# A change to a kernel

A Trainium2 kernel in raw Bass. Each change is traced through the code before it is run; then its result is given, and at the end why.

## The inputs

From the reference program:

~~~python
kernel_name = 'mk_flamingo_gated_d1_seqx_r8_f64d92'
~~~

The reference program's inputs, by name, type and shape:

~~~text
x: float32 [32, 128, 128]
itok_S_0_31: int32 [128]
ctx_1024: float32 [32, 128, 128]
g_xattn: float32 [1]
g_ffn: float32 [1]
L0_ffn_router_W: float32 [128, 15]
L0_ffn_router_b: float32 [15]
L0_ffn_sW1: float32 [128, 128]
L0_ffn_sb1: float32 [128]
L0_ffn_sW2: float32 [128, 128]
L0_ffn_sb2: float32 [128]
L0_ffn_eW1: float32 [15, 128, 128]
L0_ffn_eb1: float32 [15, 128]
L0_ffn_eW2: float32 [15, 128, 128]
L0_ffn_eb2: float32 [15, 128]
~~~

## The kernel

This version passes the check below.

~~~python
import numpy as np
import concourse.bass as bass
from concourse import mybir
from contextlib import ExitStack
F32 = mybir.dt.float32
F32R = mybir.dt.float32r
I32 = mybir.dt.int32
ALU = mybir.AluOpType
ACT = mybir.ActivationFunctionType
AX = mybir.AxisListType
EPS = 1e-5
TOPK = 3
def count(chunk, per, plus=0):
    k, r = chunk
    return k * (2 * per) + (r * per + plus)
def count_slot(chunk, per):
    k, r = chunk
    return k * per + ((r // 2 + 1) * per)
def held(eng, name, value):
    if isinstance(value, int):
        return value
    reg = eng.alloc_register(name)
    eng.reg_mov(reg, value)
    return reg
def before(chunk, n=1):
    return (chunk[0], chunk[1] - n)
def after(chunk):
    return (chunk[0], chunk[1] + 1)
def gated_moe_block(nc, x, itok, ctx_w, g_xattn, g_ffn, router_W, router_b, sW1, sb1, sW2, sb2,
                    eW1, eb1, eW2, eb2, out):
    NB, S, D = x.shape
    NMAT = ctx_w.shape[0]
    E = router_W.shape[1]
    NE = E + 1
    Q = 4
    TI = 4
    CS = Q * TI
    C = CS * NB
    NCHUNK = S // CS
    P = 128
    H = sW1.shape[1]
    assert D == P and H == P and NB == 32 and NCHUNK % 2 == 0
    NZ = 4
    NT = 8
    LAG = 5
    A_USUAL = dict(N1=0, T1=3, XT=3, CR=5, AX=6, S2=7, RS=9, NM=10, N2=10)
    B_USUAL = dict(T2=0, H2=0, LO=1, RT=2, SH=3, EX=3, CH=4, T3=7, CG=7)
    TY, YC, AY = 6, LAG - 1, 7
    def plan(c, last=NCHUNK):
        one, two = after(c), after(after(c))
        return [(one, B_USUAL)] * (last > 1) + [(two, A_USUAL)] * (last > 2)
    CTX_LOADS = 4
    CTX_PE, CTX_ACT, CTX_DVE = 6, 4, 2
    HALF = (NCHUNK - 2) * TI // 2
    CG = 4
    GROUP = [range(0, 2), range(2, 6), range(6, 10), range(10, 15)]
    PADK = TOPK + 5
    EW = E + 5
    DVE_LO = [1, 6, 10, 15]
    POOL_LO = [u for u in range(NE) if u not in DVE_LO]
    def lo_count(chunk, u, mine):
        return count(chunk, len(mine), len([v for v in mine if v <= u]))
    ctx = ExitStack()
    with ctx:
        def sb(name, shape, dt=F32):
            return ctx.enter_context(nc.sbuf_tensor(name, shape, dt))
        def ps(name, shape):
            return ctx.enter_context(nc.psum_tensor(name, shape, F32))
        def sem(name):
            return ctx.enter_context(nc.semaphore(name))
        scratch = nc.dram_tensor("gates_scratch", (NCHUNK, E, C), F32, kind="Internal").ap()
        ident = sb("ident", [P, P])
        ctxT = sb("ctxT", [P, NMAT, P])
        W1h, W1l = sb("W1h", [P, NE, H], F32R), sb("W1l", [P, NE, H], F32R)
        W2h, W2l = sb("W2h", [P, NE, D], F32R), sb("W2l", [P, NE, D], F32R)
        W2n = sb("W2n", [P, NE, D])
        rWs = sb("rWs", [P, 2, NE], F32R)
        rW = sb("rW", [P, NE])
        rb = sb("rb", [P, E])
        idx_raw, idx_neg, idx = sb("idx_raw", [1, S], I32), sb("idx_neg", [1, S], I32), sb("idx", [1, S], I32)
        gates_in, tg = sb("gates_in", [P, 2]), sb("tg", [P, 2])
        b1rows, b2rows, offrows = sb("b1rows", [NE, H]), sb("b2rows", [NE, D]), sb("offrows", [NE, D])
        b1T, nb1T, offT = sb("b1T", [P, NE]), sb("nb1T", [P, NE]), sb("offT", [P, NE])
        NTILE = NCHUNK * TI
        xs = sb("xs", [P, NTILE, D])
        xn = sb("xn", [P, TI, D])
        xn2 = sb("xn2", [P, TI, D])
        xnT = sb("xnT", [P, TI, P])
        Wg = [sb(f"Wg{p}", [P, CS, P]) for p in range(2)]
        x2h = [sb(f"x2h{p}", [P, C], F32R) for p in range(2)]
        x2l = [sb(f"x2l{p}", [P, C], F32R) for p in range(2)]
        stats1, mv1 = sb("stats1", [P, NTILE, 6]), sb("mv1", [P, NTILE, 2])
        veps1, rstd1, nmr1 = sb("veps1", [P, NTILE]), sb("rstd1", [P, NTILE]), sb("nmr1", [P, NTILE])
        stats2, mv2 = sb("stats2", [P, TI, 6]), sb("mv2", [P, TI, 2])
        veps2, rstd2, nmr2 = sb("veps2", [P, TI]), sb("rstd2", [P, TI]), sb("nmr2", [P, TI])
        mhalf = sb("mhalf", [P, NTILE])
        lg = sb("lg", [P, TI, E])
        ex = sb("ex", [P, TI, E])
        mx, sm, rs = sb("mx", [P, TI]), sb("sm", [P, TI]), sb("rs", [P, TI])
        pr = sb("pr", [P, TI, EW])
        rest = sb("rest", [P, TI, EW])
        top = sb("top", [P, TI, 8])
        cw = sb("cw", [P, TI, NE])
        cwT = [sb(f"cwT{p}", [NE, C]) for p in range(2)]
        cwB = sb("cwB", [P, E, C])
        tall = sb("t", [P, NT, C])
        t = [tall[:, n, :] for n in range(NT)]
        th = [sb(f"th{n}", [P, C], F32R) for n in range(NT)]
        tl = [sb(f"tl{n}", [P, C], F32R) for n in range(NT)]
        ysb = sb("ysb", [P, C])
        ob = [sb(f"ob{p}", [P, TI, D]) for p in range(2)]
        early = cwB[:, :, :].rearrange("p e c -> p (e c)")
        ctxn = early[:, 0:NMAT * P].rearrange("p (m d) -> p m d", m=NMAT)
        xnT0 = tall[:, :, :].rearrange("p n c -> p (n c)")[:, 0:TI * Q * P].rearrange("p (i q t) -> p i q t", i=TI, q=Q)
        W1n = early[:, NMAT * P:NMAT * P + NE * H].rearrange("p (e h) -> p e h", e=NE)
        z = [ps(f"z{n}", [P, C]) for n in range(NZ)]
        y = ps("y", [P, C])
        tp = ps("tp", [P, C])
        att = ps("att", [P, C])
        misc = ps("misc", [P, C])
        s_idx, s_gate, s_bias, s_w1, s_w2, s_rw = (sem(n) for n in
            ("idx_loaded", "g_loaded", "bias_loaded", "W1_loaded", "W2_loaded", "router_loaded"))
        s_ctx = [sem(f"ctx_loaded{n}") for n in range(CTX_LOADS)]
        s_x = [sem("x_first_loaded"), sem("x_second_loaded"), sem("x_rest_loaded")]
        s_wg = [sem(f"gathered{p}") for p in range(2)]
        s_scr = sem("gates_written")
        s_cwb = [sem(f"gates_spread{g}") for g in range(CG)]
        s_out = [sem(f"out_stored{p}") for p in range(2)]
        s_ident, s_idv, s_idxok, s_rwpad, s_tg = (sem(n) for n in
            ("ident_made", "idx_step", "idx_ready", "router_padded", "tanh_ready"))
        s_ctp, s_ctA, s_ctD = sem("ctx_transposed"), sem("ctx_copied_scalar"), sem("ctx_copied_vector")
        s_b1T, s_b1c, s_off, s_offc, s_offT, s_offr = (sem(n) for n in
            ("b1_transposed", "b1_copied", "off_summed", "off_copied", "off_transposed", "off_ready"))
        s_whi, s_wlo, s_w2lo, s_wrest = (sem(n) for n in ("W_hi_made", "W1_lo_made", "W2_lo_made", "rW_split"))
        s_zero = sem("zeros_set")
        s_fill, s_mh = sem("fillers_set"), sem("minus_half_set")
        s_bn, s_ag, s_ve, s_rs1, s_nm1, s_xn = (sem(n) for n in
            ("ln1_stats", "ln1_meanvar", "ln1_var_eps", "ln1_rstd", "ln1_shift", "ln1_done"))
        s_bn2, s_ag2, s_ve2, s_rs2, s_nm2, s_xn2 = (sem(n) for n in
            ("ln2_stats", "ln2_meanvar", "ln2_var_eps", "ln2_rstd", "ln2_shift", "ln2_done"))
        s_t1, s_e1, s_att, s_x1, s_t2, s_x2h, s_x2l = (sem(n) for n in
            ("xn_transposed", "xnT_copied", "att_done", "x1_ready", "xn2_transposed", "x2_hi", "x2_lo"))
        s_lg, s_lb, s_mx, s_sub, s_exp, s_sm, s_rc, s_pr, s_top, s_low, s_mr, s_cw = (sem(n) for n in
            ("logits", "logits_biased", "logit_max", "logits_shifted", "exps", "exp_sum", "exp_sum_inv",
             "probs", "top8", "top3", "top_removed", "gates"))
        s_t3, s_cwT = sem("gates_transposed"), sem("gatesT_copied")
        s_z, s_a, s_hi, s_loP, s_loD, s_h2 = (sem(n) for n in
            ("z_done", "t_ready", "t_hi", "t_lo_pool", "t_lo_vector", "y_added"))
        s_y, s_ys, s_t4, s_fin = (sem(n) for n in ("y_done", "y_copied", "y_transposed", "out_ready"))
        block = ctx.enter_context(nc.Block())
        LOOPS = (NCHUNK - 4) // 2
        TAIL = [(LOOPS, 1), (LOOPS, 2), (LOOPS, 3)]
        def load_x(eng, c0, c1, loaded, quarters=range(Q)):
            for q in quarters:
                rows = x.rearrange("b (c q i) d -> q b c (i d)", q=Q, i=TI)[q, :, c0:c1, :]
                eng.dma_start(xs[32 * q:32 * q + 32, c0 * TI:c1 * TI, :].rearrange("p (c i) d -> p c (i d)", i=TI),
                              rows).then_inc(loaded, 16)
        @block.sync
        def _(sp):
            def matrices_of(c):
                k, r = c
                return nc.values_load_multi_w_load_instructions(
                    idx[0:1, bass.ds(k * (2 * CS) + r * CS, CS)], engines=(sp.engine,), min_val=0, max_val=NMAT - 1,
                    skip_runtime_bounds_check_because="brought into range on the chip")[1]
            def gather(c, at, own=range(CS)):
                k, r = c
                if r >= 3 and own[0] == 0:
                    sp.wait_ge(s_att, count(before(c, 2), 1, 1))
                if r == 1:
                    sp.wait_ge(s_ctA, NMAT // TI // 2)
                    sp.wait_ge(s_ctD, NMAT // TI // 2)
                for n in own:
                    sp.dma_start(Wg[r % 2][:, n, :],
                                 ctxT[:, bass.ds(at[n], 1), :].rearrange("p a o -> p (a o)"))\
                      .then_inc(s_wg[r % 2], 16)
            def write_gates(c):
                k, r = c
                sp.wait_ge(s_cwT, count(c, 1, 1))
                sp.dma_start(scratch[bass.ds(k * 2 + r, 1), :, :].rearrange("a e c -> (a e) c"),
                             cwT[r % 2][0:E, :]).then_inc(s_scr, 16)
            def spread_gates(c, groups=range(CG)):
                k, r = c
                if groups[0] == 0:
                    written = held(sp, f"written{r}", count(c, 16, 16))
                used = [held(sp, f"used{r}_{g}", count(before(c), NE, GROUP[g][-1] + 2)) if r >= 1 else 0
                        for g in groups]
                if r == 0:
                    sp.wait_ge(s_wlo, 2)
                    sp.wait_ge(s_ctp, NMAT // TI)
                if groups[0] == 0:
                    sp.wait_ge(s_scr, written)
                for g, u in zip(groups, used):
                    es = GROUP[g]
                    if r >= 1:
                        sp.wait_ge(s_a, u)
                    src = scratch[bass.ds(k * 2 + r, 1), es[0]:es[-1] + 1, :].rearrange("a e c -> (a e c)")
                    sp.dma_start(cwB[:, es[0]:es[-1] + 1, :].rearrange("p e c -> p (e c)"),
                                 src.partition_broadcast(P)).then_inc(s_cwb[g], 16)
            def store(c):
                k, r = c
                sp.wait_ge(s_fin, count(c, 1, 1))
                for q in range(Q):
                    rows = out[:, bass.ds(k * (2 * CS) + (r * CS + TI * q), TI), :]
                    sp.dma_start(rows.rearrange("b i d -> b (i d)"),
                                 ob[r % 2][32 * q:32 * q + 32, :, :].rearrange("p i d -> p (i d)"))\
                      .then_inc(s_out[r % 2], 16)
            load_x(sp, 0, 1, s_x[0], range(0, 2))
            per = NMAT // CTX_LOADS
            for n in range(CTX_LOADS):
                sp.dma_start(ctxn[:, n * per:(n + 1) * per, :],
                             ctx_w[n * per:(n + 1) * per].rearrange("m o d -> o m d")).then_inc(s_ctx[n], 16)
            sp.dma_start(b1rows[0:E, :], eb1).then_inc(s_bias, 16)
            sp.dma_start(b1rows[E:NE, :], sb1.rearrange("(a n) -> a n", a=1)).then_inc(s_bias, 16)
            sp.dma_start(b2rows[0:E, :], eb2).then_inc(s_bias, 16)
            sp.dma_start(b2rows[E:NE, :], sb2.rearrange("(a n) -> a n", a=1)).then_inc(s_bias, 16)
            sp.dma_start(rW[:, 0:E], router_W).then_inc(s_rw, 16)
            sp.dma_start(rb[:, :], router_b.partition_broadcast(P)).then_inc(s_rw, 16)
            sp.dma_start(W1n[:, 0, :], sW1).then_inc(s_w1, 16)
            sp.dma_start(W1n[:, 1:NE, :], eW1.rearrange("e d h -> d e h")).then_inc(s_w1, 16)
            load_x(sp, 1, 2, s_x[1])
            load_x(sp, 2, NCHUNK, s_x[2])
            sp.dma_start(W2n[:, 0, :], sW2).then_inc(s_w2, 16)
            sp.dma_start(W2n[:, 1:NE, :], eW2.rearrange("e h d -> h e d")).then_inc(s_w2, 16)
            sp.wait_ge(s_idxok, 1)
            gather((0, 1), matrices_of((0, 1)))
            at = matrices_of((0, 2))
            write_gates((0, 0))
            spread_gates((0, 0))
            gather((0, 2), at)
            def beside(c, left=NCHUNK):
                if left > 3:
                    at = matrices_of(after(after(after(c))))
                    gather(after(after(after(c))), at, range(0, CS // 2))
                if c[1] > 0:
                    store(before(c))
                if left > 1:
                    write_gates(after(c))
                    spread_gates(after(c), range(0, CG - 1))
                if left > 3:
                    gather(after(after(after(c))), at, range(CS // 2, CS))
                if left > 1:
                    spread_gates(after(c), range(CG - 1, CG))
            beside((0, 0))
            with sp.Fori(0, LOOPS) as k:
                for r in (1, 2):
                    beside((k, r))
            for n, c in enumerate(TAIL[:-1]):
                beside(c, len(TAIL) - n)
            store(before(TAIL[-1]))
            store(TAIL[-1])
            for p in range(2):
                sp.wait_ge(s_out[p], 16 * Q * (NCHUNK // 2))
        @block.gpsimd
        def _(pool):
            pool.memset(ident[:, :], 0.0).then_inc(s_ident, 1)
            pool.wait_ge(s_ident, 1)
            pool.affine_select(out=ident[:, :], in_=ident[:, :], compare_op=ALU.not_equal, fill=1.0,
                               base=0, pattern=[[-1, P]], channel_multiplier=1).then_inc(s_ident, 1)
            pool.memset(cw[:, :, E:NE], 1.0).then_inc(s_fill, 1)
            pool.memset(pr[:, :, E:EW], -1.0).then_inc(s_fill, 1)
            pool.memset(mhalf[:, :], -0.5).then_inc(s_mh, 1)
            pool.memset(xnT0[:, :, :, :], 0.0).then_inc(s_zero, 1)
            pool.wait_ge(s_mh, 1)
            def rsqrt(veps, rstd, ve, rsd, turn):
                pool.wait_ge(ve, turn)
                pool.tensor_tensor(rstd, veps, mhalf[:, 0:veps.shape[-1]], ALU.pow).then_inc(rsd, 1)
            rsqrt(veps1[:, 0:TI], rstd1[:, 0:TI], s_ve, s_rs1, 1)
            rsqrt(veps1[:, TI:2 * TI], rstd1[:, TI:2 * TI], s_ve, s_rs1, 2)
            rsqrt(veps2[:, :], rstd2[:, :], s_ve2, s_rs2, 1)
            rsqrt(veps1[:, 2 * TI:2 * TI + HALF], rstd1[:, 2 * TI:2 * TI + HALF], s_ve, s_rs1, 3)
            half = NE // 2
            for m in range(2):
                pool.wait_ge(s_whi, m + 3)
                sl = slice(m * half, (m + 1) * half)
                pool.tensor_tensor(W2l[:, sl, :], W2n[:, sl, :], W2h[:, sl, :].bitcast(F32),
                                   ALU.subtract).then_inc(s_w2lo, 1)
            rsqrt(veps2[:, :], rstd2[:, :], s_ve2, s_rs2, 2)
            rsqrt(veps1[:, 2 * TI + HALF:NTILE], rstd1[:, 2 * TI + HALF:NTILE], s_ve, s_rs1, 4)
            def experts(c, todo):
                for u in range(NE):
                    for f, at in todo:
                        if at.get("RS") == u:
                            rsqrt(veps2[:, :], rstd2[:, :], s_ve2, s_rs2, count(f, 1, 1))
                    if u not in POOL_LO:
                        continue
                    n = u % NT
                    pool.wait_ge(s_hi, count(c, NE, u + 1))
                    if c[1] > 0 or u >= NT:
                        pool.wait_ge(s_h2, count(c, NE, u + 1 - NT))
                    pool.tensor_tensor(tl[n][:, :], t[n], th[n][:, :].bitcast(F32),
                                       ALU.subtract).then_inc(s_loP, 1)
            experts((0, 0), plan((0, 0)))
            with pool.Fori(0, LOOPS) as k:
                for r in (1, 2):
                    experts((k, r), plan((k, r)))
            for n, c in enumerate(TAIL):
                experts(c, plan(c, len(TAIL) - n))
        @block.tensor
        def _(pe):
            def product(ps_out, wh, wl, xh, xl, start, stop, inc=None):
                nc.tensor.matmul(ps_out, wh, xh, start=start, stop=False)
                nc.tensor.matmul(ps_out, wh, xl, start=False, stop=False)
                return nc.tensor.matmul(ps_out, wl, xh, start=False, stop=stop)
            def transpose_xn(c):
                if c[1] > 1:
                    pe.wait_ge(s_x2h, count(c, 1))
                    pe.wait_ge(s_x2l, count(c, 1))
                elif c[1] == 1:
                    pe.wait_ge(s_e1, 1)
                pe.wait_ge(s_xn, count(c, 2, 2))
                for i in range(TI):
                    mm = nc.tensor.transpose(tp[:, i * P:(i + 1) * P], xn[:, i, :], ident[:, :])
                mm.then_inc(s_t1, 1)
            def cross(c):
                pe.wait_ge(s_e1, count(c, 1, 1))
                if c[1] % 2:
                    pe.wait_ge(s_wg[1], count_slot(c, 16 * CS))
                else:
                    pe.wait_ge(s_wg[0], count_slot(before(c, 2), 16 * CS))
                pe.wait_ge(s_x1, count(c, 1))
                if c[1] > 1:
                    pe.wait_ge(s_cwT, count(before(c), 1))
                for i in range(TI):
                    for q in range(Q):
                        mm = nc.tensor.matmul(att[32 * q:32 * q + 32, i * D:(i + 1) * D],
                                              xnT[:, i, 32 * q:32 * q + 32], Wg[c[1] % 2][:, TI * q + i, :],
                                              start=True, stop=True)
                mm.then_inc(s_att, 1)
            def cross_first():
                pe.wait_ge(s_e1, 1)
                pe.wait_ge(s_ctA, NMAT // TI // 2)
                pe.wait_ge(s_ctD, NMAT // TI // 2)
                for i in range(TI):
                    for q in range(Q):
                        mm = nc.tensor.matmul(att[:, i * D:(i + 1) * D], xnT0[:, i, q, :],
                                              ctxT[:, bass.ds(at[TI * q + i], 1), :].rearrange("p a o -> p (a o)"),
                                              start=q == 0, stop=q == Q - 1)
                mm.then_inc(s_att, 1)
            def transpose_xn2(c):
                if c[1] == 0:
                    pe.wait_ge(s_e1, 2)
                if c[1] == 1:
                    pe.wait_ge(s_cwT, 1)
                pe.wait_ge(s_xn2, count(c, 2, 2))
                for i in range(TI):
                    mm = nc.tensor.transpose(tp[:, i * P:(i + 1) * P], xn2[:, i, :], ident[:, :])
                mm.then_inc(s_t2, 1)
            def router(c):
                p = c[1] % 2
                pe.wait_ge(s_x2h, count(c, 1, 1))
                pe.wait_ge(s_x2l, count(c, 1, 1))
                if c[1] == 0:
                    pe.wait_ge(s_wrest, 2)
                if c[1] > 2:
                    pe.wait_ge(s_fin, count(before(c, 2), 1))
                for i in range(TI):
                    sl = slice(i * P, (i + 1) * P)
                    nc.tensor.matmul(misc[:, i * 2 * NE:(i + 1) * 2 * NE], x2h[p][:, sl],
                                     rWs[:, :, :].rearrange("p h e -> p (h e)"), start=True, stop=False)
                    mm = nc.tensor.matmul(misc[:, i * 2 * NE:i * 2 * NE + NE], x2l[p][:, sl], rWs[:, 0, :],
                                          start=False, stop=True)
                mm.then_inc(s_lg, 1)
            def transpose_gates(c, more=True):
                pe.wait_ge(s_cw, count(c, 1, 1))
                bank = att if c[1] > 0 else tp
                if more and c[1] > 0:
                    pe.wait_ge(s_x1, count(c, 1, 2))
                for i in range(TI):
                    mm = nc.tensor.transpose(bank[0:NE, i * P:(i + 1) * P], cw[:, i, :], ident[:, :])
                mm.then_inc(s_t3, 1)
            def first(c, u):
                p = c[1] % 2
                if u == 0:
                    pe.wait_ge(s_x2l, count(c, 1, 1))
                if c[1] == 0 and u == NZ - 1:
                    pe.wait_ge(s_offr, 1)
                if c[1] > 0 or u >= NZ:
                    pe.wait_ge(s_a, count(c, NE, u + 1 - NZ))
                product(z[u % NZ][:, :], W1h[:, u, :], W1l[:, u, :], x2h[p][:, :], x2l[p][:, :],
                        True, True).then_inc(s_z, 1)
            def second(c, u):
                n = u % NT
                if u == 0 and c[1] > 0:
                    pe.wait_ge(s_ys, count(c, 1))
                pe.wait_ge(s_hi, count(c, NE, u + 1))
                if u in POOL_LO:
                    pe.wait_ge(s_loP, lo_count(c, u, POOL_LO))
                else:
                    pe.wait_ge(s_loD, lo_count(c, u, DVE_LO))
                product(y[:, :], W2h[:, u, :], W2l[:, u, :], th[n][:, :], tl[n][:, :],
                        u == 0, False).then_inc(s_h2, 1)
            def finish_y(c):
                nc.tensor.matmul(y[:, :], offrows[:, :], cwT[c[1] % 2][:, :], start=False, stop=True)\
                  .then_inc(s_y, 1)
            def transpose_y(c, logits_of):
                pe.wait_ge(s_ys, count(c, 1, 1))
                pe.wait_ge(s_lb, count(logits_of, 2, 2))
                for i in range(TI):
                    mm = nc.tensor.transpose(misc[:, i * P:(i + 1) * P], ysb[:, i * P:(i + 1) * P], ident[:, :])
                mm.then_inc(s_t4, 1)
            def transpose_ctx(m):
                pe.wait_ge(s_ctx[m * CTX_LOADS * TI // NMAT], 16)
                if m >= NZ:
                    pe.wait_ge(s_ctD if m % 2 else s_ctA, (m - NZ) // 2 + 1)
                for i in range(TI):
                    mm = nc.tensor.transpose(z[m % NZ][:, i * P:(i + 1) * P], ctxn[:, m * TI + i, :], ident[:, :])
                mm.then_inc(s_ctp, 1)
            pe.wait_ge(s_ident, 2)
            for m in range(CTX_PE):
                transpose_ctx(m)
            transpose_xn((0, 0))
            for m in range(CTX_PE, NMAT // TI):
                transpose_ctx(m)
            pe.wait_ge(s_bias, 64)
            nc.tensor.transpose(misc[:, 0:NE], b1rows[:, :], ident[0:NE, 0:NE]).then_inc(s_b1T, 1)
            pe.wait_ge(s_idxok, 1)
            at = nc.values_load_multi_w_load_instructions(
                idx[0:1, 0:CS], engines=(pe.engine,), min_val=0, max_val=NMAT - 1,
                skip_runtime_bounds_check_because="brought into range on the chip")[1]
            cross_first()
            def offsets(es):
                for e in es:
                    mm = nc.tensor.matmul(z[NZ - 1][:, e:e + 1], W2n[:, (e + 1) % NE, :], b1T[:, e:e + 1],
                                          start=True, stop=True)
                return mm
            pe.wait_ge(s_w2, 32)
            pe.wait_ge(s_b1c, 2)
            transpose_xn((0, 1))
            offsets(range(0, NE // 2))
            transpose_xn2((0, 0))
            offsets(range(NE // 2, NE)).then_inc(s_off, 1)
            router((0, 0))
            pe.wait_ge(s_offc, 1)
            nc.tensor.transpose(z[NZ - 1][0:NE, 0:P], offT[:, :], ident[:, :]).then_inc(s_offT, 1)
            cross((0, 1))
            transpose_gates((0, 0))
            pe.wait_ge(s_wlo, 2)
            def experts(c, todo, left=NCHUNK):
                for u in range(NE):
                    first(c, u)
                    if u == LAG - 1 and c[1] == 0:
                        pe.wait_ge(s_w2lo, 2)
                    if u >= LAG:
                        second(c, u - LAG)
                    elif c[1] > 0:
                        second(before(c), NE + u - LAG)
                    if u == LAG - 1 and c[1] > 0:
                        finish_y(before(c))
                    for f, at in todo:
                        if at.get("T1") == u:
                            transpose_xn(f)
                        if at.get("CR") == u:
                            cross(f)
                        if at.get("T2") == u:
                            transpose_xn2(f)
                        if at.get("RT") == u:
                            router(f)
                        if at.get("T3") == u:
                            transpose_gates(f, left > 2)
                    if u == TY and c[1] > 0:
                        transpose_y(before(c), after(c) if left > 1 else c)
            experts((0, 0), plan((0, 0)))
            with pe.Fori(0, LOOPS) as k:
                for r in (1, 2):
                    experts((k, r), plan((k, r)))
            for n, c in enumerate(TAIL):
                experts(c, plan(c, len(TAIL) - n), len(TAIL) - n)
            for u in range(NE - LAG, NE):
                second(c, u)
            finish_y(c)
            transpose_y(c, c)
        @block.scalar
        def _(act):
            act.dma_start(idx_raw[:, :], itok.rearrange("(a n) -> a n", a=1)).then_inc(s_idx, 16)
            load_x(act, 0, 1, s_x[0], range(2, Q))
            act.dma_start(gates_in[:, 0:1], g_xattn.partition_broadcast(P)).then_inc(s_gate, 16)
            act.dma_start(gates_in[:, 1:2], g_ffn.partition_broadcast(P)).then_inc(s_gate, 16)
            def norm(c, i0, dst, rstd, nmr, done, dyn):
                k, r = c
                for i in (i0, i0 + 1):
                    at = bass.ds(k * (2 * TI) + (r * TI + i), 1)
                    own = at if dyn else slice(i, i + 1)
                    last = nc.scalar.activation(dst[:, i, :], xs[:, at, :].rearrange("p a d -> p (a d)"),
                                                ACT.Identity, bias=nmr[:, own], scale=rstd[:, own])
                last.then_inc(done, 1)
            def norm1(c, i0):
                norm(c, i0, xn, rstd1, nmr1, s_xn, True)
            def norm2(c, i0):
                norm(c, i0, xn2, rstd2, nmr2, s_xn2, False)
            def copy_xnT(c):
                act.wait_ge(s_t1, count(c, 1, 1))
                if c[1] > 1:
                    act.wait_ge(s_att, count(c, 1))
                nc.scalar.activation(xnT[:, :, :].rearrange("p i t -> p (i t)"), tp[:, :], ACT.Copy).then_inc(s_e1, 1)
            def hi_x2(c):
                act.wait_ge(s_t2, count(c, 1, 1))
                if c[1] > 1:
                    act.wait_ge(s_z, count(before(c), NE))
                nc.scalar.activation(x2h[c[1] % 2][:, :], tp[:, :], ACT.Copy).then_inc(s_x2h, 1)
            def exps(c):
                act.wait_ge(s_sub, count(c, 1, 1))
                nc.scalar.activation(ex[:, :, :].rearrange("p i e -> p (i e)"),
                                     lg[:, :, :].rearrange("p i e -> p (i e)"), ACT.Exp).then_inc(s_exp, 1)
            def copy_gates(c):
                act.wait_ge(s_t3, count(c, 1, 1))
                if c[1] > 1:
                    act.wait_ge(s_y, count(before(c), 1))
                    act.wait_ge(s_scr, count(before(c), 16))
                nc.scalar.activation(cwT[c[1] % 2][:, :], (att if c[1] > 0 else tp)[0:NE, :], ACT.Copy).then_inc(s_cwT, 1)
            def copy_y(c):
                act.wait_ge(s_y, count(c, 1, 1))
                if c[1] > 0:
                    act.wait_ge(s_t4, count(c, 1))
                nc.scalar.activation(ysb[:, :], y[:, :], ACT.Copy).then_inc(s_ys, 1)
            def experts(c, todo):
                for u in range(NE):
                    n = u % NT
                    for f, at in todo:
                        if at.get("N1") == u:
                            act.wait_ge(s_t1, count(f, 1))
                        if at.get("N2") == u:
                            act.wait_ge(s_nm2, count(f, 1, 1))
                            act.wait_ge(s_t2, count(f, 1))
                    act.wait_ge(s_a, count(c, NE, u + 1))
                    if c[1] > 0 or u >= NT:
                        act.wait_ge(s_h2, count(c, NE, u + 1 - NT))
                    nc.scalar.activation(th[n][:, :], t[n], ACT.Copy).then_inc(s_hi, 1)
                    for f, at in todo:
                        for half in range(2):
                            if at.get("N1") == u - half:
                                norm1(f, 2 * half)
                            if at.get("N2") == u - half:
                                norm2(f, 2 * half)
                        if at.get("XT") == u:
                            copy_xnT(f)
                        if at.get("H2") == u:
                            hi_x2(f)
                        if at.get("EX") == u:
                            exps(f)
                        if at.get("CG") == u:
                            copy_gates(f)
                    if u == YC and c[1] > 0:
                        copy_y(before(c))
            def copy_ctx(m):
                act.wait_ge(s_ctp, m + 1)
                nc.scalar.activation(ctxT[:, m * TI:(m + 1) * TI, :].rearrange("p m o -> p (m o)"), z[m % NZ][:, :],
                                     ACT.Copy).then_inc(s_ctA, 1)
            def hi_weights(raw, hi, loaded):
                half = NE // 2
                act.wait_ge(loaded, 32)
                for m in range(2):
                    sl = slice(m * half, (m + 1) * half)
                    nc.scalar.activation(hi[:, sl, :].rearrange("p e h -> p (e h)"),
                                         raw[:, sl, :].rearrange("p e h -> p (e h)"), ACT.Copy).then_inc(s_whi, 1)
            for m in range(0, CTX_ACT, 2):
                copy_ctx(m)
            act.wait_ge(s_nm1, 1)
            norm1((0, 0), 0)
            norm1((0, 0), 2)
            for m in range(CTX_ACT, NMAT // TI, 2):
                copy_ctx(m)
            act.wait_ge(s_t1, 1)
            act.wait_ge(s_zero, 1)
            for q in range(Q):
                own = slice(32 * q, 32 * q + 32)
                last = nc.scalar.activation(xnT0[:, :, q, own], tp[:, :].rearrange("p (i t) -> p i t", i=TI)[:, :, own],
                                            ACT.Copy)
            last.then_inc(s_e1, 1)
            act.wait_ge(s_gate, 32)
            nc.scalar.activation(tg[:, :], gates_in[:, :], ACT.Tanh).then_inc(s_tg, 1)
            hi_weights(W1n, W1h, s_w1)
            act.wait_ge(s_nm1, 2)
            act.wait_ge(s_t1, 1)
            norm1((0, 1), 0)
            norm1((0, 1), 2)
            copy_xnT((0, 1))
            act.wait_ge(s_nm2, 1)
            norm2((0, 0), 0)
            norm2((0, 0), 2)
            hi_x2((0, 0))
            hi_weights(W2n, W2h, s_w2)
            exps((0, 0))
            copy_gates((0, 0))
            act.wait_ge(s_nm2, 2)
            act.wait_ge(s_t2, 1)
            norm2((0, 1), 0)
            norm2((0, 1), 2)
            act.wait_ge(s_nm1, 3)
            experts((0, 0), plan((0, 0)))
            act.wait_ge(s_nm1, 4)
            with act.Fori(0, LOOPS) as k:
                for r in (1, 2):
                    experts((k, r), plan((k, r)))
            for n, c in enumerate(TAIL):
                experts(c, plan(c, len(TAIL) - n))
            copy_y(c)
        @block.vector
        def _(dve):
            def means(stats, mv, veps, first, n, bn, ag, ve, turn, filled=False):
                if filled:
                    dve.wait_ge(s_fill, 2)
                dve.wait_ge(bn, turn)
                for i in range(first, first + n):
                    last = nc.vector.bn_aggr(mv[:, i, :], stats[:, i, :])
                last.then_inc(ag, 1)
                dve.wait_ge(ag, turn)
                nc.vector.tensor_scalar_add(veps[:, first:first + n], mv[:, first:first + n, 1], EPS).then_inc(ve, 1)
            def shifts(mv, rstd, nmr, first, n, rsd, nm, turn):
                dve.wait_ge(rsd, turn)
                nc.vector.scalar_tensor_tensor(nmr[:, first:first + n], mv[:, first:first + n, 0], -1.0,
                                               rstd[:, first:first + n], ALU.mult, ALU.mult).then_inc(nm, 1)
            def stats1_of(first, n, turn):
                dve.wait_ge(s_x[min(turn, 3) - 1], 16 * Q)
                for i in range(first, first + n):
                    bn = nc.vector.bn_stats(stats1[:, i, :], xs[:, i, :])
                bn.then_inc(s_bn, 1)
            def x_of(c, i=0, n=TI):
                k, r = c
                return xs[:, bass.ds(k * (2 * TI) + (r * TI + i), n), :].rearrange("p i d -> p (i d)")
            def add_cross(c):
                dve.wait_ge(s_att, count(c, 1, 1))
                if c[1] > 0:
                    dve.wait_ge(s_xn, count(c, 2, 2))
                nc.vector.scalar_tensor_tensor(x_of(c), att[:, :], tg[:, 0:1], x_of(c), ALU.mult, ALU.add)\
                  .then_inc(s_x1, 1)
            def stats2_of(c, i0):
                for i in (i0, i0 + 1):
                    last = nc.vector.bn_stats(stats2[:, i, :], x_of(c, i, 1))
                last.then_inc(s_bn2, 1)
            def lo_x2(c):
                p = c[1] % 2
                dve.wait_ge(s_x2h, count(c, 1, 1))
                nc.vector.tensor_tensor(x2l[p][:, :], tp[:, :], x2h[p][:, :].bitcast(F32),
                                        ALU.subtract).then_inc(s_x2l, 1)
            def over_experts(a):
                return a[:, :].unsqueeze(2).to_broadcast([P, TI, E])
            def shift_logits(c):
                dve.wait_ge(s_lg, count(c, 1, 1))
                if c[1] > 0:
                    dve.wait_ge(s_exp, count(c, 1))
                parts = misc[:, 0:TI * 2 * NE].rearrange("p (i h e) -> p i h e", i=TI, h=2)
                nc.vector.tensor_tensor(lg[:, :, :], parts[:, :, 0, 0:E],
                                        rb[:, :].unsqueeze(1).to_broadcast([P, TI, E]), ALU.add).then_inc(s_lb, 1)
                dve.wait_ge(s_lb, count(c, 2, 1))
                nc.vector.tensor_tensor(lg[:, :, :], lg[:, :, :], parts[:, :, 1, 0:E], ALU.add).then_inc(s_lb, 1)
                dve.wait_ge(s_lb, count(c, 2, 2))
                nc.vector.reduce_max(mx[:, :], lg[:, :, :], AX.X).then_inc(s_mx, 1)
                dve.wait_ge(s_mx, count(c, 1, 1))
                nc.vector.tensor_tensor(lg[:, :, :], lg[:, :, :], over_experts(mx), ALU.subtract).then_inc(s_sub, 1)
            def choose(c):
                dve.wait_ge(s_exp, count(c, 1, 1))
                nc.vector.reduce_sum(sm[:, :], ex[:, :, :], AX.X).then_inc(s_sm, 1)
                dve.wait_ge(s_sm, count(c, 1, 1))
                nc.vector.reciprocal(rs[:, :], sm[:, :]).then_inc(s_rc, 1)
                dve.wait_ge(s_rc, count(c, 1, 1))
                nc.vector.tensor_tensor(pr[:, :, 0:E], ex[:, :, :], over_experts(rs), ALU.mult).then_inc(s_pr, 1)
                dve.wait_ge(s_fill, 2)
                dve.wait_ge(s_pr, count(c, 1, 1))
                for i in range(TI):
                    last = nc.vector.max(top[:, i, :], pr[:, i, 0:E])
                last.then_inc(s_top, 1)
                dve.wait_ge(s_top, count(c, 1, 1))
                nc.vector.memset(top[:, :, TOPK:8], -1.0).then_inc(s_low, 1)
                dve.wait_ge(s_fill, 2)
                dve.wait_ge(s_low, count(c, 1, 1))
                for i in range(TI):
                    last = nc.vector.match_replace(rest[:, i, :], top[:, i, :], pr[:, i, :], 0.0)
                last.then_inc(s_mr, 1)
                dve.wait_ge(s_mr, count(c, 1, 1))
                if c[1] > 0:
                    dve.wait_ge(s_t3, count(c, 1))
                nc.vector.tensor_tensor(cw[:, :, 0:E], pr[:, :, 0:E], rest[:, :, 0:E], ALU.subtract).then_inc(s_cw, 1)
            def add_y(c):
                k, r = c
                p = r % 2
                dve.wait_ge(s_t4, count(c, 1, 1))
                if r >= 2:
                    dve.wait_ge(s_out[p], count_slot(before(c, 2), 16 * Q))
                nc.vector.scalar_tensor_tensor(ob[p][:, :, :].rearrange("p i d -> p (i d)"), misc[:, :], tg[:, 1:2],
                                               x_of(c), ALU.mult, ALU.add).then_inc(s_fin, 1)
            def scale(c, u):
                n = u % NT
                k, r = c
                dve.wait_ge(s_z, count(c, NE, u + 1))
                if r > 0 or u >= NT:
                    v = (u - NT) % NE
                    of = c if u >= NT else before(c)
                    dve.wait_ge(s_hi, count(c, NE, u + 1 - NT))
                    if v in POOL_LO:
                        dve.wait_ge(s_loP, lo_count(of, v, POOL_LO))
                    else:
                        dve.wait_ge(s_loD, lo_count(of, v, DVE_LO))
                if u == 0:
                    nc.vector.tensor_scalar(t[n], z[u % NZ][:, :], nb1T[:, 0:1], None, ALU.max).then_inc(s_a, 1)
                    return
                for g, es in enumerate(GROUP):
                    if es[0] == u - 1:
                        dve.wait_ge(s_cwb[g], count(c, 16, 16))
                nc.vector.scalar_tensor_tensor(t[n], z[u % NZ][:, :], nb1T[:, u:u + 1],
                                               cwB[:, u - 1, :], ALU.max, ALU.mult).then_inc(s_a, 1)
            def low(c, u):
                n = u % NT
                dve.wait_ge(s_hi, count(c, NE, u + 1))
                if c[1] > 0 or u >= NT:
                    dve.wait_ge(s_h2, count(c, NE, u + 1 - NT))
                nc.vector.tensor_tensor(tl[n][:, :], t[n], th[n][:, :].bitcast(F32),
                                        ALU.subtract).then_inc(s_loD, 1)
            def aggregate2(c, turn):
                dve.wait_ge(s_fill, 2)
                dve.wait_ge(s_bn2, turn)
                for i in range(TI):
                    last = nc.vector.bn_aggr(mv2[:, i, :], stats2[:, i, :])
                last.then_inc(s_ag2, 1)
                dve.wait_ge(s_ag2, count(c, 1, 1))
                nc.vector.tensor_scalar_add(veps2[:, :], mv2[:, :, 1], EPS).then_inc(s_ve2, 1)
            def experts(c, todo):
                turn = 0
                for u in range(NE):
                    for f, at in todo:
                        if at.get("S2") == u:
                            turn = held(dve, f"ln2_turn{f[1]}", count(f, 2, 2))
                            if at["AX"] < u:
                                dve.wait_ge(s_x1, count(f, 1, 1))
                    scale(c, u)
                    if u - 1 in DVE_LO:
                        low(c, u - 1)
                    if u == 2 and c[1] == 0:
                        shifts(mv1, rstd1, nmr1, 2 * TI + HALF, HALF, s_rs1, s_nm1, 4)
                    for f, at in todo:
                        if at.get("AX") == u:
                            add_cross(f)
                            if at["S2"] == u:
                                dve.wait_ge(s_x1, count(f, 1, 1))
                        if at.get("S2") == u:
                            stats2_of(f, 0)
                        if at.get("S2") == u - 1:
                            stats2_of(f, 2)
                            aggregate2(f, turn)
                        if at.get("NM") == u:
                            shifts(mv2, rstd2, nmr2, 0, TI, s_rs2, s_nm2, count(f, 1, 1))
                        if at.get("LO") == u:
                            lo_x2(f)
                        if at.get("SH") == u:
                            shift_logits(f)
                        if at.get("CH") == u:
                            choose(f)
                    if u == AY and c[1] > 0:
                        add_y(before(c))
                if NE - 1 in DVE_LO:
                    low(c, NE - 1)
            dve.wait_ge(s_idx, 16)
            nc.vector.tensor_scalar(idx_neg[:, :], idx_raw[:, :], 0.0, float(NMAT), ALU.is_lt, ALU.mult).then_inc(s_idv, 1)
            dve.wait_ge(s_idv, 1)
            nc.vector.tensor_tensor(idx_raw[:, :], idx_raw[:, :], idx_neg[:, :], ALU.add).then_inc(s_idv, 1)
            dve.wait_ge(s_idv, 2)
            nc.vector.tensor_scalar(idx[:, :], idx_raw[:, :], 0.0, float(NMAT - 1), ALU.max, ALU.min).then_inc(s_idxok, 1)
            def copy_ctx(m):
                dve.wait_ge(s_ctp, m + 1)
                nc.vector.tensor_copy(ctxT[:, m * TI:(m + 1) * TI, :].rearrange("p m o -> p (m o)"), z[m % NZ][:, :])\
                  .then_inc(s_ctD, 1)
            stats1_of(0, TI, 1)
            means(stats1, mv1, veps1, 0, TI, s_bn, s_ag, s_ve, 1)
            for m in range(1, CTX_DVE, 2):
                copy_ctx(m)
            shifts(mv1, rstd1, nmr1, 0, TI, s_rs1, s_nm1, 1)
            for m in range(CTX_DVE + 1, NMAT // TI, 2):
                copy_ctx(m)
            nc.vector.memset(rW[:, E:NE], 0.0).then_inc(s_rwpad, 1)
            dve.wait_ge(s_rwpad, 1)
            dve.wait_ge(s_rw, 32)
            nc.vector.tensor_copy(rWs[:, 0, :], rW[:, :]).then_inc(s_wrest, 1)
            dve.wait_ge(s_wrest, 1)
            nc.vector.tensor_tensor(rWs[:, 1, :], rW[:, :], rWs[:, 0, :].bitcast(F32), ALU.subtract).then_inc(s_wrest, 1)
            dve.wait_ge(s_b1T, 1)
            nc.vector.tensor_copy(b1T[:, :], misc[:, 0:NE]).then_inc(s_b1c, 1)
            nc.vector.tensor_scalar(nb1T[:, 0:1], misc[:, E:NE], -1.0, None, ALU.mult)
            nc.vector.tensor_scalar(nb1T[:, 1:NE], misc[:, 0:E], -1.0, None, ALU.mult).then_inc(s_b1c, 1)
            stats1_of(TI, TI, 2)
            means(stats1, mv1, veps1, TI, TI, s_bn, s_ag, s_ve, 2)
            half = NE // 2
            for m in range(2):
                dve.wait_ge(s_whi, m + 1)
                sl = slice(m * half, (m + 1) * half)
                nc.vector.tensor_tensor(W1l[:, sl, :], W1n[:, sl, :], W1h[:, sl, :].bitcast(F32),
                                        ALU.subtract).then_inc(s_wlo, 1)
            shifts(mv1, rstd1, nmr1, TI, TI, s_rs1, s_nm1, 2)
            dve.wait_ge(s_tg, 1)
            dve.wait_ge(s_xn, 2)
            add_cross((0, 0))
            dve.wait_ge(s_x1, 1)
            stats2_of((0, 0), 0)
            stats2_of((0, 0), 2)
            aggregate2((0, 0), 2)
            shifts(mv2, rstd2, nmr2, 0, TI, s_rs2, s_nm2, 1)
            stats1_of(2 * TI, HALF, 3)
            means(stats1, mv1, veps1, 2 * TI, HALF, s_bn, s_ag, s_ve, 3)
            lo_x2((0, 0))
            shifts(mv1, rstd1, nmr1, 2 * TI, HALF, s_rs1, s_nm1, 3)
            dve.wait_ge(s_fill, 2)
            dve.wait_ge(s_off, 1)
            nc.vector.tensor_copy(offT[:, :], z[NZ - 1][:, 0:NE]).then_inc(s_offc, 1)
            shift_logits((0, 0))
            dve.wait_ge(s_offT, 1)
            nc.vector.tensor_tensor(offrows[:, :], z[NZ - 1][0:NE, 0:P], b2rows[:, :], ALU.add).then_inc(s_offr, 1)
            choose((0, 0))
            add_cross((0, 1))
            dve.wait_ge(s_x1, 2)
            stats2_of((0, 1), 0)
            stats2_of((0, 1), 2)
            aggregate2((0, 1), 4)
            stats1_of(2 * TI + HALF, HALF, 4)
            shifts(mv2, rstd2, nmr2, 0, TI, s_rs2, s_nm2, 2)
            means(stats1, mv1, veps1, 2 * TI + HALF, HALF, s_bn, s_ag, s_ve, 4)
            experts((0, 0), plan((0, 0)))
            with dve.Fori(0, LOOPS) as k:
                for r in (1, 2):
                    experts((k, r), plan((k, r)))
            for n, c in enumerate(TAIL):
                experts(c, plan(c, len(TAIL) - n))
            add_y(c)
_INS = ['x', 'itok_S_0_31', 'ctx_1024', 'g_xattn', 'g_ffn', 'L0_ffn_router_W', 'L0_ffn_router_b', 'L0_ffn_sW1',
        'L0_ffn_sb1', 'L0_ffn_sW2', 'L0_ffn_sb2', 'L0_ffn_eW1', 'L0_ffn_eb1', 'L0_ffn_eW2', 'L0_ffn_eb2']
def kernel(**inputs):
    import numpy as _np
    import concourse.bacc as _bacc
    from concourse import mybir as _mybir
    from concourse.bass_utils import run_bass_kernel_spmd as _run
    nc = _bacc.Bacc("TRN2", target_bir_lowering=False, num_devices=1)
    arrays, args = {}, []
    for name in _INS:
        a = _np.ascontiguousarray(inputs[name])
        arrays[f"in_{name}"] = a
        args.append(nc.dram_tensor(f"in_{name}", a.shape, _mybir.dt.from_np(a.dtype), kind="ExternalInput").ap())
    x = arrays["in_x"]
    out = nc.dram_tensor("out_dram", x.shape, _mybir.dt.from_np(x.dtype), kind="ExternalOutput").ap()
    gated_moe_block(nc, *args, out)
    r = _run(nc, [arrays], core_ids=[0])
    return r.results[0]["out_dram"]
~~~

## The check

Each version is built for the chip and then run in the instruction-level simulator with its race detector on. The run must end, and the outputs must be finite and agree with the reference within bounds. A version can fail by a data race, a semaphore race, a deadlock, NaN or inf, wrong values, a read of memory that it has not written, or a refusal by the build. The simulator fills memory that was never written with NaN and refuses most reads of bytes that still belong to an earlier tile. The race detector takes semaphore waits and drains, with what follows from them, as order. Queue order serves between TensorE's matmuls and transposes, except in the row-tile case below; on another engine it does not order a compute instruction's write after an earlier compute instruction's read, whatever the distance. It also counts as data races, when nothing orders them, two engines on one PSUM bank and 32-partition quadrant, reads included; two matmuls from different row tiles of one tiling mode into one bank and quadrant; and two Pool instructions in which different Q7 cores both read or both write the same 16 partitions, the cores being counted from each operand's start partition. A wait on an engine's compute instruction covers its earlier compute instructions. Most reads of SBUF or PSUM bytes last written under another tensor's name are refused, padding included.

## Change 1, to the kernel above

~~~diff
--- before.py
+++ after.py
@@ -45,10 +45,11 @@
     LAG = 5
     A_USUAL = dict(N1=0, T1=3, XT=3, CR=5, AX=6, S2=7, RS=9, NM=10, N2=10)
     B_USUAL = dict(T2=0, H2=0, LO=1, RT=2, SH=3, EX=3, CH=4, T3=7, CG=7)
+    B_FIRST = dict(T2=2, H2=0, LO=0, RT=3, SH=0, EX=0, CH=1, T3=5, CG=5)
     TY, YC, AY = 6, LAG - 1, 7
     def plan(c, last=NCHUNK):
         one, two = after(c), after(after(c))
-        return [(one, B_USUAL)] * (last > 1) + [(two, A_USUAL)] * (last > 2)
+        return [(one, B_USUAL if c[1] > 0 else B_FIRST)] * (last > 1) + [(two, A_USUAL)] * (last > 2)
     CTX_LOADS = 4
     CTX_PE, CTX_ACT, CTX_DVE = 6, 4, 2
     HALF = (NCHUNK - 2) * TI // 2
@@ -218,9 +219,9 @@
             sp.dma_start(W1n[:, 0, :], sW1).then_inc(s_w1, 16)
             sp.dma_start(W1n[:, 1:NE, :], eW1.rearrange("e d h -> d e h")).then_inc(s_w1, 16)
             load_x(sp, 1, 2, s_x[1])
-            load_x(sp, 2, NCHUNK, s_x[2])
             sp.dma_start(W2n[:, 0, :], sW2).then_inc(s_w2, 16)
             sp.dma_start(W2n[:, 1:NE, :], eW2.rearrange("e h d -> h e d")).then_inc(s_w2, 16)
+            load_x(sp, 2, NCHUNK, s_x[2])
             sp.wait_ge(s_idxok, 1)
             gather((0, 1), matrices_of((0, 1)))
             at = matrices_of((0, 2))
@@ -266,14 +267,15 @@
                 pool.tensor_tensor(rstd, veps, mhalf[:, 0:veps.shape[-1]], ALU.pow).then_inc(rsd, 1)
             rsqrt(veps1[:, 0:TI], rstd1[:, 0:TI], s_ve, s_rs1, 1)
             rsqrt(veps1[:, TI:2 * TI], rstd1[:, TI:2 * TI], s_ve, s_rs1, 2)
-            rsqrt(veps2[:, :], rstd2[:, :], s_ve2, s_rs2, 1)
-            rsqrt(veps1[:, 2 * TI:2 * TI + HALF], rstd1[:, 2 * TI:2 * TI + HALF], s_ve, s_rs1, 3)
-            half = NE // 2
-            for m in range(2):
+            def lo_w2(m):
+                sl = slice(m * NE // 2, (m + 1) * NE // 2)
                 pool.wait_ge(s_whi, m + 3)
-                sl = slice(m * half, (m + 1) * half)
                 pool.tensor_tensor(W2l[:, sl, :], W2n[:, sl, :], W2h[:, sl, :].bitcast(F32),
                                    ALU.subtract).then_inc(s_w2lo, 1)
+            lo_w2(0)
+            rsqrt(veps2[:, :], rstd2[:, :], s_ve2, s_rs2, 1)
+            lo_w2(1)
+            rsqrt(veps1[:, 2 * TI:2 * TI + HALF], rstd1[:, 2 * TI:2 * TI + HALF], s_ve, s_rs1, 3)
             rsqrt(veps2[:, :], rstd2[:, :], s_ve2, s_rs2, 2)
             rsqrt(veps1[:, 2 * TI + HALF:NTILE], rstd1[:, 2 * TI + HALF:NTILE], s_ve, s_rs1, 4)
             def experts(c, todo):
@@ -425,10 +427,9 @@
                 return mm
             pe.wait_ge(s_w2, 32)
             pe.wait_ge(s_b1c, 2)
+            offsets(range(NE)).then_inc(s_off, 1)
             transpose_xn((0, 1))
-            offsets(range(0, NE // 2))
             transpose_xn2((0, 0))
-            offsets(range(NE // 2, NE)).then_inc(s_off, 1)
             router((0, 0))
             pe.wait_ge(s_offc, 1)
             nc.tensor.transpose(z[NZ - 1][0:NE, 0:P], offT[:, :], ident[:, :]).then_inc(s_offT, 1)
@@ -569,6 +570,7 @@
             act.wait_ge(s_gate, 32)
             nc.scalar.activation(tg[:, :], gates_in[:, :], ACT.Tanh).then_inc(s_tg, 1)
             hi_weights(W1n, W1h, s_w1)
+            hi_weights(W2n, W2h, s_w2)
             act.wait_ge(s_nm1, 2)
             act.wait_ge(s_t1, 1)
             norm1((0, 1), 0)
@@ -578,7 +580,6 @@
             norm2((0, 0), 0)
             norm2((0, 0), 2)
             hi_x2((0, 0))
-            hi_weights(W2n, W2h, s_w2)
             exps((0, 0))
             copy_gates((0, 0))
             act.wait_ge(s_nm2, 2)
@@ -777,12 +778,12 @@
             nc.vector.tensor_scalar(nb1T[:, 1:NE], misc[:, 0:E], -1.0, None, ALU.mult).then_inc(s_b1c, 1)
             stats1_of(TI, TI, 2)
             means(stats1, mv1, veps1, TI, TI, s_bn, s_ag, s_ve, 2)
-            half = NE // 2
-            for m in range(2):
+            def lo_w1(m):
                 dve.wait_ge(s_whi, m + 1)
-                sl = slice(m * half, (m + 1) * half)
+                sl = slice(m * NE // 2, (m + 1) * NE // 2)
                 nc.vector.tensor_tensor(W1l[:, sl, :], W1n[:, sl, :], W1h[:, sl, :].bitcast(F32),
                                         ALU.subtract).then_inc(s_wlo, 1)
+            lo_w1(0)
             shifts(mv1, rstd1, nmr1, TI, TI, s_rs1, s_nm1, 2)
             dve.wait_ge(s_tg, 1)
             dve.wait_ge(s_xn, 2)
@@ -792,13 +793,13 @@
             stats2_of((0, 0), 2)
             aggregate2((0, 0), 2)
             shifts(mv2, rstd2, nmr2, 0, TI, s_rs2, s_nm2, 1)
+            dve.wait_ge(s_off, 1)
+            nc.vector.tensor_copy(offT[:, :], z[NZ - 1][:, 0:NE]).then_inc(s_offc, 1)
+            lo_w1(1)
             stats1_of(2 * TI, HALF, 3)
             means(stats1, mv1, veps1, 2 * TI, HALF, s_bn, s_ag, s_ve, 3)
             lo_x2((0, 0))
-            shifts(mv1, rstd1, nmr1, 2 * TI, HALF, s_rs1, s_nm1, 3)
             dve.wait_ge(s_fill, 2)
-            dve.wait_ge(s_off, 1)
-            nc.vector.tensor_copy(offT[:, :], z[NZ - 1][:, 0:NE]).then_inc(s_offc, 1)
             shift_logits((0, 0))
             dve.wait_ge(s_offT, 1)
             nc.vector.tensor_tensor(offrows[:, :], z[NZ - 1][0:NE, 0:P], b2rows[:, :], ALU.add).then_inc(s_offr, 1)
@@ -808,8 +809,9 @@
             stats2_of((0, 1), 0)
             stats2_of((0, 1), 2)
             aggregate2((0, 1), 4)
+            shifts(mv1, rstd1, nmr1, 2 * TI, HALF, s_rs1, s_nm1, 3)
+            shifts(mv2, rstd2, nmr2, 0, TI, s_rs2, s_nm2, 2)
             stats1_of(2 * TI + HALF, HALF, 4)
-            shifts(mv2, rstd2, nmr2, 0, TI, s_rs2, s_nm2, 2)
             means(stats1, mv1, veps1, 2 * TI + HALF, HALF, s_bn, s_ag, s_ve, 4)
             experts((0, 0), plan((0, 0)))
             with dve.Fori(0, LOOPS) as k:
~~~

### Trace

1. The diff, hunk by hunk.
 - A new dict `B_FIRST` moves the slots of the "one" chunk: T2=2, H2=0, LO=0, RT=3, SH=0, EX=0, CH=1, T3=5, CG=5. `plan` uses it when `c[1] == 0`, which is only `c=(0,0)`. Touches banks `tp`, `misc`, `att` and semaphores `s_t2`, `s_x2h`, `s_x2l`, `s_lg`, `s_sub`, `s_exp`, `s_cw`, `s_t3`, `s_cwT`.
 - SP: the `W2n` loads go before `load_x(sp, 2, NCHUNK, ...)` (`s_w2`, `s_x[2]`).
 - Pool: `lo_w2(m)` halves are interleaved with `rsqrt` (`s_whi`, `s_w2lo`, `s_rs2`, `s_rs1`).
 - PE: all `offsets` go before `transpose_xn((0, 1))` (`z[3]`, `s_off`).
 - ACT: `hi_weights(W2n, ...)` moves up (two hunks, `s_whi`).
 - DVE: `lo_w1` is split; the `offT` copy moves up; the turn-3 `shifts` moves after `aggregate2((0, 1), 4)`, and the turn-2 `mv2` shift moves ahead of `stats1_of`.

2. Slices. GROUP ends at `range(10, 15)` and DVE_LO holds 15, so E=15 and NE=16. `m * NE // 2` gives 0, 8, 16, the same slices as `half=8`. Nothing changes in coverage.

3. SP loads. Neither moved DMA has a wait before it, and `s_w2` still totals 32 and `s_x[2]` 64. DVE waits `s_x[2]` in `stats1_of(2 * TI, HALF, 3)`. Only the time shifts. Closed.

4. ACT and Pool in the preamble. ACT increments `s_whi` to 1, 2 for W1, then to 3, 4 for W2, in the same order as before. `hi_weights(W2n, ...)` waits only for the DMA count `s_w2 >= 32`. Pool's `lo_w2(0)` waits `s_whi >= 3`, then `rsqrt` waits `s_ve2 >= 1`, which DVE gives in `aggregate2((0, 0), 2)`. Does DVE need something from Pool before that? It needs `s_rs1 >= 2`, which Pool issues before `lo_w2(0)`. DVE's `add_cross((0, 0))` needs `s_att >= 1`, `s_tg` and `s_xn >= 2`, all of which come before ACT's second weight conversion. No cycle.

5. PE offsets. `z[3]` last held the ctx transpose m=7, copied by DVE, and `cross_first` waits `s_ctD >= NMAT // TI // 2`, which is 4 (m=1,3,5,7). The operands are covered by `pe.wait_ge(s_w2, 32)` and `pe.wait_ge(s_b1c, 2)`. The reader is DVE's `offT` copy after `dve.wait_ge(s_off, 1)`, and the next write of `z[3]` waits `s_offc`. Only one engine at a time is on that bank. Closed.

6. DVE preamble. `lo_w1(1)` waits `s_whi >= 2`; its increment takes `s_wlo` to 2, needed by PE just before `experts` and by SP in `spread_gates((0, 0))`, both later. Shift turn 3 waits `s_rs1 >= 3`; Pool reaches it after `lo_w2(1)`, with `s_ve >= 3` already given by `means(..., 3)`. Shift turn 2 of `mv2` waits `s_rs2 >= 2`, which Pool does next, after `s_ve2 >= 2`. `s_nm1` reaches 3 and `s_nm2` reaches 2 for ACT, which waits `s_nm2 >= 2` and later `s_nm1 >= 3`. All satisfied.

7. `experts((0, 0))` with `B_FIRST`, u=0 to 3. PE issues `first` for u=0,1,2 with no `s_a` wait (`c[1] > 0 or u >= NZ` is false). At u=2 it runs `transpose_xn2((0, 1))`, waiting `s_cwT >= 1` and `s_xn2 >= 4`, both from the preamble. ACT at u=0, after `th`, sits in `hi_x2((0, 1))` for `s_t2 >= 2`. Does this block PE's path to u=2? No, PE needs nothing from ACT's experts there. DVE at u=0 does `scale`, then `lo_x2` after `s_x2h >= 2`. PE at u=3 passes `s_offr >= 1`, then `router((0, 1))` after `s_x2h` and `s_x2l` reach 2, so `s_lg` is 2. DVE's `shift_logits` follows, then ACT's `exps`. No cycle so far.

8. Continuing. ACT then does `norm1((0, 2), 0)` at u=0 and `norm1((0, 2), 2)` at u=1 after `s_a >= 2`. DVE gives that in `scale(c, 1)`, once `s_cwb[0]` is 16. `s_xn` reaches 6, so PE's `transpose_xn((0, 2))` at u=3 proceeds. DVE's `choose((0, 1))` at u=1 has `s_exp >= 2` and `s_t3 >= 1`, so `s_cw` reaches 2. PE at u=4 needs `s_a >= 1` and `s_w2lo >= 2`; at u=5, `s_a >= 2`, `s_hi >= 1`, `s_loP >= 1`. All reachable.

9. PE at u=5. `plan` lists `one` first and `two` second, and the loop `for f, at in todo` finishes every test for `one` before `two`. For `one=(0,1)`, `at.get("T3") == u` holds (T3=5), so `transpose_gates((0, 1), left > 2)` runs, with `left` = NCHUNK; three tail chunks plus chunk 0 make NCHUNK at least 4, so `more` is True. For `two=(0,2)`, CR=5 puts `cross((0, 2))` after it on the same queue. What does the gate transpose wait for?
 - `pe.wait_ge(s_cw, count(c, 1, 1))`: 2, satisfied.
 - `if more and c[1] > 0: pe.wait_ge(s_x1, count(c, 1, 2))`: 0 + 1 + 2 = 3.

10. Who raises `s_x1` to 3? Only `add_cross` increments it. `add_cross((0, 0))` makes 1 and `add_cross((0, 1))` makes 2, in the preamble. The third is `add_cross((0, 2))` at AX=6, which waits `s_att >= count((0, 2), 1, 1)` = 3. `s_att` is 1 from `cross_first`, 2 from `cross((0, 1))`, and 3 only from `cross((0, 2))`, queued on PE behind the wait. Could DVE pass without it? Even before AX, DVE's `scale(c, 6)` needs `s_z >= 7`, and `first(c, 6)` is behind the same wait. So `s_x1` stays at 2. With `B_USUAL`, T3=7 is after CR=5 and AX=6, so the same wait is met there.

11. The others. ACT stops at u=5 in `copy_gates((0, 1))` on `s_t3 >= 2`. SP stops in `write_gates((0, 1))` on `s_cwT >= 2`. Pool stops on `s_hi`. The Trainium skill's overview page says engines run their own instruction streams and meet only through semaphores, so nothing else frees PE.

12. Weighing. The preamble moves close at their waits, and no unordered pair shows before u=5. The cycle of step 10 is independent of timing: PE waits `s_x1 >= 3`, DVE waits on PE. The forecast is a deadlock in the first `experts` call, at the gate transpose of chunk (0,1).

Verdict before the run: it deadlocks (chance of passing: 2 in 100).

### Result

The version deadlocked.

~~~text
DeadlockException: Deadlock detected!
simulate(): machine quiescent with 18 timeline(s) still parked — deadlock:
  Core 0: PE waits for DVE, DVE waits for PE.
  The program has branches, so an instruction said to be still to come may never run.
  Core 0: PE is stuck at I-1695 (Matmult, kernel.py:371): x1_ready (Sem158) is 2 and must be >= 3. DVE I-3855 (TensorScalarPtr, kernel.py:625) would add 1, but 
~~~

## Trying a fix

Step 10 found this cycle: PE I-1695 waits for `x1_ready` (`s_x1`) at 2 to be 3, and DVE's increment needs PE; the message is cut after "but". `T3=5` in `B_FIRST` sets it off. With the wait on `s_x1` kept as it is, a repair must put the gate transpose behind `cross((0, 2))` and `add_cross((0, 2))`; slot 6 does, without loosening the guard on `att`.

~~~diff
--- before.py
+++ after.py
@@ -46,5 +46,5 @@
     A_USUAL = dict(N1=0, T1=3, XT=3, CR=5, AX=6, S2=7, RS=9, NM=10, N2=10)
     B_USUAL = dict(T2=0, H2=0, LO=1, RT=2, SH=3, EX=3, CH=4, T3=7, CG=7)
-    B_FIRST = dict(T2=2, H2=0, LO=0, RT=3, SH=0, EX=0, CH=1, T3=5, CG=5)
+    B_FIRST = dict(T2=2, H2=0, LO=0, RT=3, SH=0, EX=0, CH=1, T3=6, CG=6)
     TY, YC, AY = 6, LAG - 1, 7
     def plan(c, last=NCHUNK):
~~~

PE now issues `cross((0, 2))` at u=5 and `first(c, 6)` before the gate transpose, so `scale(c, 6)` and `add_cross((0, 2))` on DVE can run and raise `s_x1` to 3. ACT reaches `copy_gates` after `th` of u=6, which needs only `s_a` at 7. The `att` bank keeps its usual order of use. The remaining risk is a race from the moved preamble lines that the deadlock hid; their waits appear to cover it. Chance of passing: 90 in 100.

The patched version passed the check.

The run confirms that slot 6 removes the cycle and that no race hidden behind it fails the check; the patched version was not run on a chip. The patch cures the fault: `T3` and `CG` stay one slot ahead of `B_USUAL`, and the one slot given up is what the wait on `s_x1` requires. No second place needs mending. `CG=6` was not tested alone; by the code `CG=5` would close no cycle.

## Why change 1 failed

The deciding rule is that a wait can be met only if neither the increments that it still needs, nor anything that these in turn wait for, stands behind it on the waiting engine's own queue. Here the increment is on DVE, and what it waits for, `cross((0, 2))`, is behind the wait on PE. The code gives this order, and the message confirms that PE and DVE wait for each other at `s_x1`.

The wait protects bank `att`, which `add_cross` reads and the gate transpose overwrites. Before the change, `T3=7` stood after `CR=5` and `AX=6`, so the same wait was met.

A chip would hang too (not run): the Trainium skill's page on debugging hangs lists unsatisfiable semaphore waits as a cause.

The trace in hindsight. The forecast of the trace was right, and steps 9 and 10 decided it. The patched version differs from the failing one only in `T3` and `CG`, so its pass settles that the moved preamble code in steps 3 to 6 and the other `B_FIRST` slots in steps 7 and 8 pass the check. The stops of ACT, SP and Pool in step 11 are not named in the printed part of the message, so they remain likely.

To carry over. When a schedule table moves a step that waits on a semaphore earlier, find the increment that meets the wait, follow what that increment itself waits for across the engines, and check that nothing in this chain stands behind the wait on the waiting engine's own queue, later steps of the same slot included.
